# Windowed and compressed top-8 attention with an FP8-rounded matmul and residual

A Trainium2 kernel in Tile, and a series of changes to it. Each change is traced through the code, then its result is given.

The loop over `s` is a software pipeline over 256 units, each of them one 128-row chunk and two heads. A unit passes through `queries`, `normalize`, key transposes, `scores`, `weigh`, `settle`, probability transposes, `values` and `to_output` in that order, over six steps. `chunk_prep` and `chunk_eight` are generators that two `steps()` calls a step advance by one yield each. PSUM's eight banks are shared out as two `pp`, two `qp`, two for `sc`, one `ctx` and one `out`. Semaphores follow from the tile accesses, and `tc.manual_schedule()` keeps each engine's instructions in code order.

## The inputs

The reference program's inputs, by name, type and shape:

~~~text
L0_attn_hidden_states: float32 [4, 1024, 512]
L0_attn_Wq: float32 [512, 2048]
L0_attn_bq: float32 [2048]
L0_attn_Wcmp: float32 [512, 1]
L0_attn_bcmp: float32 [1]
L0_attn_Wk: float32 [512, 128]
L0_attn_bk: float32 [128]
L0_attn_Wv: float32 [512, 128]
L0_attn_bv: float32 [128]
L0_attn_Wlk: float32 [512, 2048]
L0_attn_blk: float32 [2048]
L0_attn_Wlv: float32 [512, 2048]
L0_attn_blv: float32 [2048]
L0_attn_qn_w: float32 [128]
L0_attn_kn_w: float32 [128]
L0_attn_Wo: float32 [2048, 512]
L0_attn_bo: float32 [512]
L0_ffn_input2: float32 [512, 512]
L0_ffn_scale: float32 []
L0_ffn_scale1: float32 []
~~~

## The kernel

This version passes the check below.

~~~python
import math
from contextlib import ExitStack
import numpy as np
import concourse.bass as bass
import concourse.tile as tile
from concourse import mybir
from concourse.bass import ds, ts
from concourse.masks import make_identity
from concourse._compat import with_exitstack
F32 = mybir.dt.float32
BF16 = mybir.dt.bfloat16
U32 = mybir.dt.uint32
AF = mybir.ActivationFunctionType
ALU = mybir.AluOpType
AX = mybir.AxisListType
P = 128
D = 128
RATIO = 4
ROPE = 64
HALF = ROPE // 2
BLK = 32
NB = P // BLK
EPS_LN = 1e-5
EPS_RMS = 1e-6
NEG = -1e30
TAKEN = 3e38
TAKEN_FROM = 1e38
FP8_MIN_NORMAL = 2.0**-6
FP8_OVERFLOW = 1.1 * 2.0**119
@with_exitstack
def kernel_body(
    ctx: ExitStack,
    tc: tile.TileContext,
    hidden: bass.AP,
    Wq: bass.AP,
    bq: bass.AP,
    Wcmp: bass.AP,
    bcmp: bass.AP,
    Wk: bass.AP,
    bk: bass.AP,
    Wv: bass.AP,
    bv: bass.AP,
    Wlk: bass.AP,
    blk: bass.AP,
    Wlv: bass.AP,
    blv: bass.AP,
    qn_w: bass.AP,
    kn_w: bass.AP,
    Wo: bass.AP,
    bo: bass.AP,
    input2: bass.AP,
    scale: bass.AP,
    scale1: bass.AP,
    rope: bass.AP,
    rows: bass.AP,
    out: bass.AP,
):
    nc = tc.nc
    B, S, HID = hidden.shape
    NH = Wq.shape[1] // D
    KK = HID // P
    NCH = S // P
    NU = NH // 2
    NE = P // RATIO
    NT = B * NCH
    NN = NT * NU
    assert S // RATIO <= 2 * P and NU == 8 and HID == 512
    const = ctx.enter_context(tc.tile_pool(name="const", bufs=1))
    work = ctx.enter_context(tc.tile_pool(name="work", bufs=2))
    dram = ctx.enter_context(tc.tile_pool(name="dram", bufs=2, space=bass.MemoryType.DRAM))
    psum = ctx.enter_context(tc.tile_pool(name="psum", bufs=2, space=bass.MemoryType.PSUM))
    def blocks(v):
        return v.rearrange("p (b i) -> p b i", i=BLK)
    def scratch(name, shape=(P, 512), dtype=F32):
        return work.tile(list(shape), dtype, tag="scratch", name=name, bufs=2)
    def pp(name):
        return psum.tile([P, 512], F32, tag="pp", name=name, bufs=2)
    ctx.enter_context(tc.manual_schedule())
    x_tiles, angles = {}, {}
    def load_x(t, purpose):
        b, c = divmod(t, NCH)
        xt = work.tile([P, HID], F32, tag="x", name=f"x_{purpose}_{t}")
        nc.sync.dma_start(xt, hidden[b, ts(c, P), :])
        x_tiles[purpose, t] = xt
    def load_angles(t):
        c = t % NCH
        cs = work.tile([P, ROPE], F32, tag="cs", name=f"cs_{t}")
        nc.sync.dma_start(cs, rope[ts(c, P), :])
        cse = work.tile([NE, ROPE], F32, tag="cse", name=f"cse_{t}")
        nc.sync.dma_start(
            cse, rope.rearrange("(n r) f -> n r f", r=RATIO)[ts(c, NE), RATIO - 1, :]
        )
        angles[t] = (cs, cse)
    wqk_sb = [const.tile([P, KK, 512], F32, name=f"wqk_{u}") for u in range(NU)]
    wlv_sb = [const.tile([P, KK, 256], F32, name=f"wlv_{u}") for u in range(NU)]
    wo_sb = [const.tile([P, 2, HID], F32, name=f"wo_{u}") for u in range(NU)]
    def load_wqk(u, engine):
        for i, w in enumerate((Wq, Wlk)):
            engine.dma_start(
                wqk_sb[u][:, :, ts(i, 256)], w[:, ts(u, 256)].rearrange("(k p) n -> p k n", p=P)
            )
    def load_wlv(u, engine):
        engine.dma_start(wlv_sb[u], Wlv[:, ts(u, 256)].rearrange("(k p) n -> p k n", p=P))
    def load_wo(u, engine):
        engine.dma_start(wo_sb[u], Wo[ts(u, 256), :].rearrange("(h p) n -> p h n", p=P))
    load_x(0, "norm")
    load_wqk(0, nc.sync)
    load_x(1, "norm")
    load_angles(0)
    wkv_sb = const.tile([P, KK, 2 * D + 1], F32, name="wkv_sb")
    nc.sync.dma_start(wkv_sb[:, :, 0:D], Wk.rearrange("(k p) n -> p k n", p=P))
    nc.sync.dma_start(wkv_sb[:, :, D : 2 * D], Wv.rearrange("(k p) n -> p k n", p=P))
    load_wlv(0, nc.sync)
    load_wqk(1, nc.sync)
    load_angles(1)
    load_wlv(1, nc.sync)
    load_wqk(2, nc.sync)
    load_wlv(2, nc.sync)
    with nc.allow_non_contiguous_dma(reason="512 words once"):
        nc.scalar.dma_start(
            wkv_sb[:, :, 2 * D : 2 * D + 1], Wcmp.rearrange("(k p) o -> p k o", p=P)
        )
    bias_f = work.tile([P, 1024], F32, tag="probT", name="bias_f", bufs=1)[0:BLK, 0:512]
    nc.vector.memset(bias_f, 0.0)
    nc.scalar.dma_start(bias_f[0:NU, 0:256], bq.rearrange("(u n) -> u n", u=NU))
    nc.scalar.dma_start(bias_f[0:NU, 256:512], blk.rearrange("(u n) -> u n", u=NU))
    bkv_sb = const.tile([NE, 2 * D], F32, name="bkv_sb")
    nc.scalar.dma_start(bkv_sb[:, 0:D], bk.partition_broadcast(NE))
    nc.scalar.dma_start(bkv_sb[:, D : 2 * D], bv.partition_broadcast(NE))
    norm_w = const.tile([P, 2, D], F32, name="norm_w")
    nc.scalar.dma_start(norm_w[:, 0, :], qn_w.partition_broadcast(P))
    nc.scalar.dma_start(norm_w[:, 1, :], kn_w.partition_broadcast(P))
    blv_n = work.tile([P, 2, P], F32, tag="cT", name="blv_n", bufs=1)[0:NH, 0, :]
    nc.scalar.dma_start(blv_n, blv.rearrange("(h d) -> h d", h=NH))
    bcmp_sb = const.tile([P, 1], F32, name="bcmp_sb")
    nc.scalar.dma_start(bcmp_sb, bcmp.partition_broadcast(P))
    scales = const.tile([P, 2], F32, name="scales")
    nc.scalar.dma_start(scales[:, 0:1], scale.partition_broadcast(P))
    nc.scalar.dma_start(scales[:, 1:2], scale1.partition_broadcast(P))
    nhalf = const.tile([P, 4], F32, name="nhalf")
    nc.vector.memset(nhalf, -0.5)
    logits = const.tile([P, BLK], F32, name="logits")
    nc.vector.memset(logits, 0.0)
    picks = const.tile([P, NE], F32, name="picks")
    ident = const.tile([P, P], F32, name="ident")
    make_identity(nc, ident)
    inv = const.tile([P, 1], F32, name="inv")
    bias_b = const.tile([P, 512], BF16, name="bias_b")
    nc.vector.memset(bias_b, 0.0)
    sel = const.tile([P, NU], BF16, name="sel")
    mask_b = const.tile([P, 2 * P + NE], BF16, name="mask_b")
    bo_sb = const.tile([P, HID], F32, name="bo_sb")
    blvT = const.tile([P, NH], F32, name="blvT")
    def small_constants():
        nc.vector.tensor_scalar(
            norm_w[:, 0, :], norm_w[:, 0, :], 1.0 / math.sqrt(D), None, ALU.mult
        )
        part = work.tile([P, 1024], F32, tag="probB", name="part", bufs=1).bitcast(BF16)
        part = part[0:BLK, 0:512]
        nc.vector.tensor_copy(bias_b[0:BLK, :], bias_f)
        nc.vector.tensor_tensor(bias_f, bias_f, bias_b[0:BLK, :], ALU.subtract)
        nc.vector.tensor_copy(part, bias_f)
        nc.vector.tensor_copy(bias_b[BLK : 2 * BLK, :], part)
        nc.vector.tensor_tensor(bias_f, bias_f, part, ALU.subtract)
        nc.vector.tensor_copy(bias_b[2 * BLK : 3 * BLK, :], bias_f)
        nc.vector.tensor_tensor(
            sel, ident[:, 0:NU], ident[:, BLK : BLK + NU], ALU.add
        )
        nc.vector.tensor_tensor(
            sel, sel, ident[:, 2 * BLK : 2 * BLK + NU], ALU.add
        )
    def pick_tokens():
        nc.gpsimd.memset(picks, 1.0)
        for base, step, mult in ((0, -RATIO, 1), (RATIO - 1, RATIO, -1)):
            nc.gpsimd.affine_select(
                out=picks,
                in_=picks,
                compare_op=ALU.is_ge,
                fill=0.0,
                base=base,
                pattern=[[step, NE]],
                channel_multiplier=mult,
            )
    def masks():
        mask_f = scratch("mask_f")
        nc.gpsimd.memset(mask_f[:, 0 : 2 * P + NE], 0.0)
        for cols, step, base, mult in (
            (ds(0, P), 1, 0, -1),
            (ds(P, P), -1, 0, 1),
            (ds(2 * P, NE), -RATIO, 1 - RATIO, 1),
        ):
            n = NE if step == -RATIO else P
            nc.gpsimd.affine_select(
                out=mask_f[:, cols],
                in_=mask_f[:, cols],
                compare_op=ALU.is_ge,
                fill=NEG,
                base=base,
                pattern=[[step, n]],
                channel_multiplier=mult,
            )
        nc.vector.tensor_copy(mask_b, mask_f[:, 0 : 2 * P + NE])
    def late_constants():
        nc.scalar.dma_start(bo_sb, bo.partition_broadcast(P))
        nc.vector.tensor_tensor(inv, scales[:, 0:1], scales[:, 1:2], ALU.mult)
        nc.vector.reciprocal(inv, inv)
        bp = pp("blvT_ps")
        nc.tensor.transpose(bp[:, 0:NH], blv_n, ident[:NH, :NH])
        nc.scalar.activation(blvT, bp[:, 0:NH], AF.Copy, scale=0.5)
    def quantize(dst, src, scalar, tag, m=None):
        v = scratch(f"qv_{tag}") if tag[0] == "x" else src
        if m is None:
            m = scratch(f"qm_{tag}")
        nc.vector.tensor_scalar(v, src, scalar, None, ALU.mult)
        nc.vector.tensor_scalar(
            m.bitcast(U32), v.bitcast(U32), 0x7F800000, None, ALU.bitwise_and
        )
        nc.vector.tensor_scalar(m, m, FP8_MIN_NORMAL, 1.5 * 2.0**20, ALU.max, ALU.mult)
        nc.gpsimd.tensor_tensor(v, v, m, ALU.add)
        yield
        nc.gpsimd.tensor_tensor(v, v, m, ALU.subtract)
        yield
        nc.gpsimd.tensor_scalar(m, v, FP8_OVERFLOW, 0.0, ALU.mult, ALU.mult)
        yield
        nc.gpsimd.tensor_tensor(dst, v, m, ALU.add)
        yield
    w2_sb = const.tile([P, KK, HID], BF16, name="w2_sb")
    w2_raw = [wo_sb[NU // 2 + k][:, 0, :] for k in range(KK)]
    def round_w2():
        for k in range(KK):
            spare = wo_sb[NU // 2 + k][:, 1, :]
            yield from quantize(w2_sb[:, k, :], w2_raw[k], scales[:, 1:2], f"w2_{k}", spare)
    def rstd_of(ss, n, mul, eps, name):
        r = work.tile([P, 4], F32, tag="rstd", name=name, bufs=4)
        r = r[: ss.shape[0], 0:n]
        nc.gpsimd.tensor_scalar(r, ss, mul, eps, ALU.mult, ALU.add)
        nc.gpsimd.tensor_tensor(r, r, nhalf[: ss.shape[0], 0:n], ALU.pow)
        return r
    def square_sum(acc, src, name):
        junk = work.tile([P, D], BF16, tag="junk", name=f"junk_{name}", bufs=1)
        nc.scalar.activation(junk[: src.shape[0]], src, AF.Square, accum_out=acc)
    def rotate(th, cs, nh, a, name):
        p = th.shape[0]
        a = a.rearrange("p (h t f) -> p h t f", h=nh, t=2)
        bb = work.tile([P, 4, 2, HALF], F32, tag="ropeb", name=f"rb_{name}", bufs=1)
        bb = bb[:p, 0:nh]
        x12 = th[:, :, 0:ROPE].rearrange("p h (t f) -> p h t f", t=2)
        def wide(v):
            return v.unsqueeze(1).unsqueeze(1).to_broadcast([p, nh, 2, HALF])
        nc.gpsimd.tensor_tensor(bb, x12, wide(cs[:, HALF:ROPE]), ALU.mult)
        nc.vector.tensor_tensor(a, x12, wide(cs[:, 0:HALF]), ALU.mult)
        nc.vector.tensor_tensor(x12[:, :, 0, :], a[:, :, 0, :], bb[:, :, 1, :], ALU.subtract)
        nc.vector.tensor_tensor(x12[:, :, 1, :], a[:, :, 1, :], bb[:, :, 0, :], ALU.add)
    entries = {}
    chunks = {}
    def chunk_prep(t):
        b, c = divmod(t, NCH)
        xt = x_tiles.pop(("norm", t))
        if c == 0:
            entries[b] = (
                work.tile([P, 2 * P], F32, tag="ckT", name=f"ckT_{b}"),
                work.tile([P, 2, D], F32, tag="cv", name=f"cv_{b}"),
            )
        ckT, cv = entries[b]
        st = work.tile([P, 8], F32, tag="lnst", name=f"lnst_{t}")
        nc.vector.bn_stats(st[:, 0:6], xt)
        nc.vector.bn_aggr(st[:, 6:8], st[:, 0:6])
        r = rstd_of(st[:, 7:8], 1, 1.0, EPS_LN, f"lnr_{t}")
        yield "A0"
        if c == 0:
            nc.gpsimd.memset(cv, 0.0)
        yield "B0"
        xn = scratch(f"xn_{t}")
        nc.vector.tensor_scalar(xn, xt, st[:, 6:7], r, ALU.subtract, ALU.mult)
        yield "A1"
        yield "B1"
        xp = pp(f"xp_{t}")
        for k in range(KK):
            nc.tensor.transpose(xp[:, ts(k, P)], xn[:, ts(k, P)], ident)
        yield "A2"
        xnT = work.tile([P, KK, P], F32, tag="xnT", name=f"xnT_{t}")
        nc.scalar.copy(xnT.rearrange("p k s -> p (k s)"), xp)
        chunks[t] = xnT
        yield "B2"
        yp = pp(f"yp_{t}")
        for k in range(KK):
            nc.tensor.matmul(
                yp[:, 0 : 2 * D + 1],
                xnT[:, k, :],
                wkv_sb[:, k, :],
                start=(k == 0),
                stop=(k == KK - 1),
            )
        yield "A3"
        y = scratch(f"y_{t}")[:, 0 : 2 * D + 1]
        nc.scalar.copy(y[:, 0 : 2 * D], yp[:, 0 : 2 * D])
        nc.gpsimd.memset(y[:, 2 * D : 2 * D + 1], 1.0)
        nc.vector.tensor_scalar(
            logits[:, 0:1], yp[:, 2 * D : 2 * D + 1], bcmp_sb, None, ALU.add
        )
        row = work.tile([P, 2, BLK], F32, tag="row", name=f"row_{t}", bufs=1)
        red = work.tile([P, BLK // RATIO], F32, tag="red", name=f"red_{t}", bufs=1)
        nc.vector.transpose(row[:, 0, :], logits)
        fours = row[:, 0, :].rearrange("p (n r) -> p n r", r=RATIO)
        nc.vector.tensor_reduce(red, fours, AX.X, ALU.max)
        nc.vector.tensor_tensor(
            fours, fours, red.unsqueeze(2).to_broadcast([P, BLK // RATIO, RATIO]), ALU.subtract
        )
        nc.scalar.activation(row[:, 0, :], row[:, 0, :], AF.Exp)
        yield "B3"
        yield "A4"
        spread_w = work.tile([P, NE], F32, tag="spread", name=f"spread_{t}", bufs=1)
        nc.vector.transpose(row[:, 1, :], row[:, 0, :])
        nc.vector.tensor_scalar(spread_w, picks, row[:, 1, 0:1], None, ALU.mult)
        yield "B4"
        ep = pp(f"ep_{t}")
        nc.tensor.matmul(ep[0:NE, 0 : 2 * D + 1], spread_w, y, start=True, stop=True)
        yield "A5"
        total = work.tile([NE, 1], F32, tag="total", name=f"total_{t}", bufs=1)
        kv = work.tile([NE, 2, D], F32, tag="kv", name=f"kv_{t}", bufs=1)
        nc.vector.reciprocal(total, ep[0:NE, 2 * D : 2 * D + 1])
        nc.vector.scalar_tensor_tensor(
            kv.rearrange("p h d -> p (h d)"),
            ep[0:NE, 0 : 2 * D],
            total,
            bkv_sb,
            ALU.mult,
            ALU.add,
        )
        yield "B5"
        g, o = divmod(c * NE, P)
        nc.scalar.copy(cv[o : o + NE, g, :], kv[:, 1, :])
        ess = work.tile([NE, 1], F32, tag="ess", name=f"ess_{t}", bufs=1)
        square_sum(ess, kv[:, 0, :], f"e{t}")
        er = rstd_of(ess, 1, 1.0 / D, EPS_RMS, f"er_{t}")
        ck = kv[:, 0:1, :]
        yield "A6"
        yield "B6"
        nc.vector.scalar_tensor_tensor(
            ck[:, 0, :], ck[:, 0, :], er, norm_w[0:NE, 1, :], ALU.mult, ALU.mult
        )
        ra = work.tile([NE, ROPE], F32, tag="ra_e", name=f"ra_e{t}", bufs=1)
        rotate(ck, angles[t][1], 1, ra, f"e{t}")
        yield "A7"
        yield "B7"
        cp = pp(f"cp_{t}")
        nc.tensor.transpose(cp[:, 0:NE], ck[:, 0, :], ident[:NE, :NE])
        yield "A8"
        nc.vector.tensor_copy(ckT[:, ts(c, NE)], cp[:, 0:NE])
        yield "B8"
    def chunk_eight(t):
        xt, xnT = x_tiles["sum", t], chunks[t]
        x8 = work.tile([P, KK * P], BF16, tag="x8", name=f"x8_{t}", bufs=1)
        src = xnT.rearrange("p k s -> p (k s)")
        yield from quantize(x8, src, scales[:, 0:1], f"x_{t}")
        fp = pp(f"fp_{t}")
        for k in range(KK):
            nc.tensor.matmul(
                fp, x8[:, ts(k, P)], w2_sb[:, k, :], start=(k == 0), stop=(k == KK - 1)
            )
        yield
        f = scratch(f"f_{t}")
        nc.vector.scalar_tensor_tensor(f, fp, inv, bo_sb, ALU.mult, ALU.add)
        nc.gpsimd.tensor_tensor(xt, xt, f, ALU.add)
    units = {}
    def place(n):
        return divmod(n, NU)
    def queries(n):
        t, u = place(n)
        xnT = chunks[t]
        qp = psum.tile([P, 512], F32, tag="qp", name=f"qp_{n}")
        for k in range(KK):
            nc.tensor.matmul(qp, xnT[:, k, :], wqk_sb[u][:, k, :], start=(k == 0), stop=False)
        nc.tensor.matmul(
            qp, sel[:, u : u + 1].to_broadcast([P, P]), bias_b, start=False, stop=True
        )
        ss = work.tile([P, 4], F32, tag="ss", name=f"ss_{n}")
        units[n] = {"qp": qp, "ss": ss}
    def squares(n, heads):
        w = units[n]
        for i in heads:
            square_sum(w["ss"][:, i : i + 1], w["qp"][:, ts(i, D)], f"{n}_{i}")
    def spread(n):
        w = units[n]
        w["r"] = rstd_of(w["ss"], 4, 1.0 / D, EPS_RMS, f"r_{n}")
    def normalize(n):
        t, u = place(n)
        w = units[n]
        qp, r = w.pop("qp"), w["r"]
        th = work.tile([P, 4, D], F32, tag="th", name=f"th_{n}", bufs=1)
        for i in range(4):
            nc.vector.scalar_tensor_tensor(
                th[:, i, :],
                qp[:, ts(i, D)],
                r[:, i : i + 1],
                norm_w[:, i // 2, :],
                ALU.mult,
                ALU.mult,
            )
        thb = work.tile([P, NB, 2, 2 * BLK], F32, tag="thb", name=f"thb_{n}", bufs=1)
        spare = thb.rearrange("p b t x -> p (b t x)")[:, 0 : 4 * ROPE]
        rotate(th, angles[t][0], 4, spare, f"{n}")
        w["th"], w["thb"] = th, thb
    def by_dma(n):
        return NU <= n < NN - 1
    def turn_keys_here(n):
        w = units[n]
        th = w.pop("th")
        w.pop("thb")
        w["tq"] = tq = pp(f"tq_{n}")
        for i in range(4):
            nc.tensor.transpose(tq[:, ts(i, P)], th[:, i, :], ident)
    def keep_keys(n):
        w = units[n]
        tq = w.pop("tq").rearrange("p (t g a i) -> p t g a i", t=2, g=2, a=NB)
        qT, lkT = key_tiles(n)
        nc.scalar.copy(qT.rearrange("p a (i g) -> p g a i", g=2), tq[:, 0])
        nc.vector.tensor_copy(lkT.rearrange("p a (g i) -> p g a i", g=2), tq[:, 1])
    def key_tiles(n):
        w = units[n]
        qT = work.tile([P, NB, 2 * BLK], F32, tag="qT", name=f"qT_{n}", bufs=3)
        lkT = work.tile([P, NB, 2 * BLK], F32, tag="lkT", name=f"lkT_{n}", bufs=NU + 3)
        w["qT"], w["lkT"] = qT.rearrange("p a (i g) -> p (a i) g", g=2), lkT
        return qT, lkT
    def turn_keys(n):
        w = units[n]
        th = w.pop("th").rearrange("p g (b i) -> p b g i", i=BLK)
        thb = w.pop("thb")
        nc.vector.transpose(
            thb[:, :, 0, :].rearrange("p b (i g) -> p b g i", g=2), th[:, :, 0:2, :]
        )
        nc.vector.transpose(
            thb[:, :, 1, :].rearrange("p b (g i) -> p b g i", g=2), th[:, :, 2:4, :]
        )
        turned = dram.tile([NB, NB, BLK, 4 * BLK], F32, tag="qk", name=f"qk_{n}")
        for a in range(NB):
            nc.sync.dma_start(
                turned[a].rearrange("b j x -> j b x"),
                thb[ds(a * BLK, BLK)].rearrange("p b t x -> p b (t x)"),
            )
        w["turned"] = turned
    def fetch_keys(n):
        w = units[n]
        turned = w.pop("turned").rearrange("a b j (t x) -> t (b j) a x", t=2)
        for tile_, of in zip(key_tiles(n), (0, 1)):
            nc.sync.dma_start(tile_, turned[of])
    def values_of(n):
        t, u = place(n)
        xnT = chunks[t]
        vp = pp(f"vp_{n}")
        for k in range(KK):
            nc.tensor.matmul(
                vp[:, 0:256],
                xnT[:, k, :],
                wlv_sb[u][:, k, :],
                start=(k == 0),
                stop=(k == KK - 1),
            )
        units[n]["vp"] = vp
    def keep_values(n):
        w = units[n]
        lv = work.tile([P, 2, D], F32, tag="lv", name=f"lv_{n}", bufs=NU + 2)
        nc.scalar.copy(lv.rearrange("p h d -> p (h d)"), w.pop("vp")[:, 0:256])
        w["lv"] = lv
    probs = [work.tile([P, 512], F32, name=f"prob_{h}", bufs=1) for h in range(2)]
    def columns(n):
        t, _ = place(n)
        c = t % NCH
        lo = 0 if c else P
        m = (c + 1) * NE
        return c, m, ds(lo, 2 * P - lo), ds(2 * P, m)
    def scores(n, h):
        t, _ = place(n)
        c, m, loc, spa = columns(n)
        w = units[n]
        qT, lkT = w["qT"], w["lkT"]
        ckT, _ = entries[t // NCH]
        if not h:
            w["sc"] = psum.tile([P, 2, 512], F32, tag="sc", name=f"sc_{n}", bufs=1)
        sc = w["sc"][:, h, :]
        q = qT[:, :, h]
        if c:
            nc.tensor.matmul(
                blocks(sc[:, 0:P]),
                q,
                units[n - NU]["lkT"][:, :, ds(h * BLK, BLK)],
                start=True,
                stop=True,
            )
        nc.tensor.matmul(
            blocks(sc[:, P : 2 * P]), q, lkT[:, :, ds(h * BLK, BLK)], start=True, stop=True
        )
        nc.tensor.matmul(sc[:, spa], q, ckT[:, 0:m], start=True, stop=True)
    def weigh(n):
        c, m, loc, spa = columns(n)
        w = units[n]
        sc = w.pop("sc")
        top = work.tile([P, 2, 8], F32, tag="top", name=f"top_{n}")
        neg = work.tile([P, 2, 2], F32, tag="neg", name=f"neg_{n}")
        tot = work.tile([P, 2, 2], F32, tag="tot", name=f"tot_{n}")
        taken = work.tile([P, 2, 2 * P], BF16, tag="taken", name=f"taken_{n}", bufs=1)
        if n % (NU * NCH) == 0:
            for prob in probs:
                nc.gpsimd.memset(prob[:, 2 * P + NE : 4 * P], 0.0)
        for h in range(2):
            nc.vector.tensor_tensor_reduce(
                sc[:, h, loc],
                sc[:, h, loc],
                mask_b[:, loc],
                -1.0,
                TAKEN,
                ALU.add,
                ALU.min,
                neg[:, h, 0:1],
            )
        last = sc[:, :, ds(2 * P + m - NE, NE)]
        nc.vector.tensor_tensor(
            last,
            last,
            mask_b[:, 2 * P : 2 * P + NE].unsqueeze(1).to_broadcast([P, 2, NE]),
            ALU.add,
        )
        for h in range(2):
            nc.vector.max(top[:, h, :], sc[:, h, spa])
        nc.vector.tensor_scalar(neg[:, :, 1], top[:, :, 0], -1.0, 1e29, ALU.mult, ALU.min)
        for h in range(2):
            nc.scalar.activation(
                probs[h][:, loc],
                sc[:, h, loc],
                AF.Exp,
                bias=neg[:, h, 0:1],
                scale=-1.0,
                accum_out=tot[:, h, 0:1],
            )
        for h in range(2):
            nc.scalar.activation(probs[h][:, spa], sc[:, h, spa], AF.Exp, bias=neg[:, h, 1:2])
        for h in range(2):
            nc.vector.match_replace(taken[:, h, 0:m], top[:, h, :], sc[:, h, spa], TAKEN)
        w.update(tot=tot, taken=taken)
    def settle(n):
        c, m, loc, spa = columns(n)
        w = units[n]
        tot, taken = w["tot"], w.pop("taken")
        for h in range(2):
            nc.vector.scalar_tensor_tensor(
                probs[h][:, spa],
                taken[:, h, 0:m],
                TAKEN_FROM,
                probs[h][:, spa],
                ALU.is_ge,
                ALU.mult,
                accum_out=tot[:, h, 1:2],
            )
        nc.vector.tensor_scalar(tot, tot, 1e-9, None, ALU.max)
        nc.vector.reciprocal(tot, tot)
        for h in range(2):
            nc.vector.tensor_scalar(
                probs[h][:, spa], probs[h][:, spa], tot[:, h, 1:2], None, ALU.mult
            )
    def settle_window(n):
        _, _, loc, _ = columns(n)
        tot = units[n].pop("tot")
        for h in range(2):
            nc.scalar.mul(probs[h][:, loc], probs[h][:, loc], tot[:, h, 0:1])
    def parts_of(n):
        c, m, _, _ = columns(n)
        return range(0 if c else 1, 3 if m <= P else 4)
    def of_heads(tile_, n):
        g = 2 * len(parts_of(n))
        return tile_[:, 0 : NB * g * BLK].rearrange("p (b g i) -> p b g i", g=g, i=BLK)
    def turn(n):
        parts = parts_of(n)
        g = len(parts)
        pb = work.tile([P, 1024], F32, tag="probB", name=f"probB_{n}", bufs=1)
        pb = of_heads(pb, n)
        for h in range(2):
            prob = probs[h]
            nc.vector.transpose(
                pb[:, :, ds(h * g, g), :],
                prob[:, parts[0] * P : (parts[-1] + 1) * P].rearrange(
                    "p (g b i) -> p b g i", b=NB, i=BLK
                ),
            )
        turned = dram.tile([P, 1024], F32, tag="pr", name=f"pr_{n}")
        turned = turned[:, 0 : NB * 2 * g * BLK]
        nc.sync.dma_start(turned, pb.rearrange("p b g i -> p (b g i)"))
        units[n]["pr"] = turned
    def turn_here(n):
        w, parts = units[n], parts_of(n)
        g = len(parts)
        w["tp"] = []
        for h in range(2):
            prob = probs[h]
            if h and g == 2:
                tp = tp[:, g * P :]
            else:
                tp = pp(f"tp_{n}_{h}")
            for i in range(g):
                nc.tensor.transpose(tp[:, ts(i, P)], prob[:, ts(parts[i], P)], ident)
            w["tp"].append(tp[:, 0 : g * P])
    def keep_turned(n):
        w, g = units[n], len(parts_of(n))
        probT = work.tile([P, 1024], F32, tag="probT", name=f"probT_{n}", bufs=1)
        probT = of_heads(probT, n)
        for h, tp in enumerate(w.pop("tp")):
            (nc.vector.tensor_copy if h else nc.scalar.copy)(
                probT[:, :, ds(h * g, g), :],
                tp.rearrange("p (g a i) -> p a g i", a=NB, i=BLK),
            )
        w["probT"] = probT
    def fetch(n):
        probT = work.tile([P, 1024], F32, tag="probT", name=f"probT_{n}", bufs=1)
        probT = of_heads(probT, n)
        turned = units[n].pop("pr").rearrange("(a j) (b x) -> b j a x", a=NB, b=NB)
        for b in range(NB):
            nc.sync.dma_start(
                probT[ds(b * BLK, BLK)].rearrange("j a g i -> j a (g i)"), turned[b]
            )
        units[n]["probT"] = probT
    def values(n):
        t, _ = place(n)
        _, cv = entries[t // NCH]
        w, parts = units[n], parts_of(n)
        cp = psum.tile([P, 2, P], F32, tag="ctx", name=f"cp_{n}", bufs=1)
        probT = w.pop("probT")
        for h in range(2):
            for i in parts:
                if i < 2:
                    v = (w if i else units[n - NU])["lv"][:, h, :]
                else:
                    v = cv[:, i - 2, :]
                nc.tensor.matmul(
                    blocks(cp[:, h, :]),
                    v,
                    probT[:, :, h * len(parts) + i - parts[0], :],
                    start=(i == parts[0]),
                    stop=(i == parts[-1]),
                )
        w["cp"] = cp
    def keep_context(n):
        _, u = place(n)
        w = units[n]
        cT = work.tile([P, 2, P], F32, tag="cT", name=f"cT_{n}", bufs=1)
        cp = w.pop("cp")
        for h in range(2):
            nc.scalar.activation(
                cT[:, h, :],
                cp[:, h, :],
                AF.Identity,
                bias=blvT[:, 2 * u + h : 2 * u + h + 1],
                scale=0.5,
            )
        w["cT"] = cT
    outs = {}
    def to_output(n):
        t, u = place(n)
        b, c = divmod(t, NCH)
        if u == 0:
            outs[t] = psum.tile([P, HID], F32, tag="out", name=f"op_{t}", bufs=1)
        op, cT = outs[t], units[n].pop("cT")
        for h in range(2):
            nc.tensor.matmul(
                op,
                cT[:, h, :],
                wo_sb[u][:, h, :],
                start=(u == 0 and h == 0),
                stop=(u == NU - 1 and h == 1),
            )
        if u == NU - 1:
            xt = x_tiles.pop(("sum", t))
            nc.vector.tensor_tensor(xt, xt, op, ALU.add)
            nc.sync.dma_start(out[b, ts(c, P), :], xt)
    running = []
    def steps(n=1):
        for g in running:
            for _ in range(n):
                next(g, None)
    def until(g, step):
        for at in g:
            if at == step:
                break
    def for_unit(n, *todo):
        if 0 <= n < NN:
            for f, *more in todo:
                f(n, *more)
    first, rounding = chunk_prep(0), round_w2()
    until(first, "A1")
    until(first, "B2")
    small_constants()
    pick_tokens()
    masks()
    for s in range(-3, NN + 2):
        t, u = place(s)
        if s == -2 or u == 7 and 0 <= t and t + 2 < NT:
            running = [*running[-2:], chunk_prep(t + 2)]
        if u == 3 and 0 <= t < NT:
            load_x(t, "sum")
        if u == 6 and 0 <= t < NT:
            running = [*running[-2:], chunk_eight(t)]
        if u == 4 and 0 <= t and t + 2 < NT:
            load_x(t + 2, "norm")
        for_unit(s, (scores, 0), (scores, 1))
        for_unit(s - 2, (keep_context,))
        for_unit(s, (weigh,))
        for_unit(s + 3, (queries,))
        if s + 2 < NU:
            for_unit(s + 2, (turn_keys_here,))
        for_unit(s, (settle,))
        if s < 0:
            until(first, ("B3", "B4", "B6")[s + 3])
        steps()
        for_unit(s + 3, (squares, (0, 1, 2, 3)), (spread,))
        if s + 2 < NU:
            for_unit(s + 2, (keep_keys,))
        for_unit(s, (settle_window,))
        for_unit(s - 2, (to_output,))
        steps()
        if by_dma(s):
            turn(s)
        if s == -1:
            until(first, "B7")
        for_unit(s + 1, (values_of,))
        if s == -1:
            until(first, "B8")
        if not by_dma(s):
            for_unit(s, (turn_here,))
        for_unit(s + 3, (normalize,))
        for_unit(s - 1, (values,))
        if by_dma(s):
            fetch(s)
        else:
            for_unit(s, (keep_turned,))
        if s + 3 >= NU:
            for_unit(s + 3, (turn_keys,), (fetch_keys,))
        for_unit(s + 1, (keep_values,))
        if s < NU:
            if s == -1:
                late_constants()
                for k in range(KK):
                    nc.scalar.dma_start(w2_raw[k], input2[ts(k, P), :])
            if 0 <= s < KK:
                for _ in range(4):
                    next(rounding, None)
            if 3 <= s + 6 < NU:
                load_wqk(s + 6, nc.scalar)
            if 3 <= s + 4 < NU:
                load_wlv(s + 4, nc.scalar)
            if 0 <= s + 1 < NU:
                load_wo(s + 1, nc.scalar)
        if u == 6 and 0 <= t and t + 2 < NT:
            load_angles(t + 2)
        units.pop(s - 1 - NU, None)
_INS = [
    "L0_attn_hidden_states", "L0_attn_Wq", "L0_attn_bq", "L0_attn_Wcmp", "L0_attn_bcmp",
    "L0_attn_Wk", "L0_attn_bk", "L0_attn_Wv", "L0_attn_bv", "L0_attn_Wlk", "L0_attn_blk",
    "L0_attn_Wlv", "L0_attn_blv", "L0_attn_qn_w", "L0_attn_kn_w", "L0_attn_Wo", "L0_attn_bo",
    "L0_ffn_input2", "L0_ffn_scale", "L0_ffn_scale1",
]
_OUTS = [((4, 1024, 512), "float32")]
def _constants(seq):
    freq = np.float32(1.0) / np.float32(10000.0) ** (
        np.arange(HALF, dtype=np.float32) * np.float32(2.0 / ROPE)
    )
    ang = np.arange(seq, dtype=np.float32)[:, None] * freq[None, :]
    rope = np.concatenate([np.cos(ang), np.sin(ang)], axis=1).astype(np.float32)
    r = np.arange(P) % 32
    rows = [(r // 3 == s) for s in range(3)] + [(r % 3 == k) for k in range(3)]
    return {"rope": rope, "rows": np.stack(rows, axis=1).astype(np.float32)}
def kernel(**inputs):
    import concourse.bacc as _bacc
    from concourse.bass_utils import run_bass_kernel_spmd as _run
    nc = _bacc.Bacc("TRN2", target_bir_lowering=False, num_devices=1)
    given = {name: np.ascontiguousarray(inputs[name]).reshape(np.shape(inputs[name]) or (1,)) for name in _INS}
    given.update(_constants(given[_INS[0]].shape[1]))
    arrays, args = {}, []
    for name, a in given.items():
        arrays[f"in_{name}_dram"] = a
        args.append(
            nc.dram_tensor(
                f"in_{name}_dram", a.shape, mybir.dt.from_np(a.dtype), kind="ExternalInput"
            ).ap()
        )
    for i, (shape, dtype) in enumerate(_OUTS):
        dt = mybir.dt.from_np(np.dtype(dtype))
        args.append(nc.dram_tensor(f"out_{i}_dram", shape, dt, kind="ExternalOutput").ap())
    with tile.TileContext(nc) as tc:
        kernel_body(tc, *args)
    r = _run(nc, [arrays], core_ids=[0])
    return r.results[0]["out_0_dram"]
~~~

## The check

Each version is built for the chip and then run in the instruction-level simulator with its race detector on. The run must end, and the outputs must be finite and agree with the reference within bounds. A version can fail by a data race (a PSUM bank conflict among them), a semaphore race, a deadlock, NaN or inf, wrong values, a read of memory that it has not written, or a refusal by the build. The simulator fills memory that was never written with NaN and refuses most reads of bytes that still belong to an earlier tile. Tile gives a tile its slot at its first write; tiles of one tag take their slots in the order in which the code first writes them, while other ready work may be reordered; a deadlock over slots is found when the kernel is built.

## Change 1, to the kernel above

~~~diff
--- before.py
+++ after.py
@@ -207,6 +207,21 @@
         bp = pp("blvT_ps")
         nc.tensor.transpose(bp[:, 0:NH], blv_n, ident[:NH, :NH])
         nc.scalar.activation(blvT, bp[:, 0:NH], AF.Copy, scale=0.5)
+    first_row = {}
+    def load_first_row(u):
+        row = work.tile([P, 1024], F32, tag="probB", name=f"first_row_{u}", bufs=1)[:, 0:512]
+        for i, w in enumerate((Wq, Wlk)):
+            nc.sync.dma_start(row[:, ts(i, 256)], w[0, ts(u, 256)].partition_broadcast(P))
+        first_row[u] = row
+    def fold_first_row(u):
+        w = wqk_sb[u]
+        nc.vector.tensor_tensor(
+            w, w, first_row.pop(u).unsqueeze(1).to_broadcast([P, KK, 512]), ALU.subtract
+        )
+        for i, bias in enumerate((bq, blk)):
+            nc.sync.dma_start(
+                w[0:1, 0, ts(i, 256)], bias[ts(u, 256)].partition_broadcast(1)
+            )
     def quantize(dst, src, scalar, tag, m=None):
         v = scratch(f"qv_{tag}") if tag[0] == "x" else src
         if m is None:
@@ -249,6 +264,7 @@
             return v.unsqueeze(1).unsqueeze(1).to_broadcast([p, nh, 2, HALF])
         nc.gpsimd.tensor_tensor(bb, x12, wide(cs[:, HALF:ROPE]), ALU.mult)
         nc.vector.tensor_tensor(a, x12, wide(cs[:, 0:HALF]), ALU.mult)
+        yield
         nc.vector.tensor_tensor(x12[:, :, 0, :], a[:, :, 0, :], bb[:, :, 1, :], ALU.subtract)
         nc.vector.tensor_tensor(x12[:, :, 1, :], a[:, :, 1, :], bb[:, :, 0, :], ALU.add)
     entries = {}
@@ -270,16 +286,25 @@
         if c == 0:
             nc.gpsimd.memset(cv, 0.0)
         yield "B0"
+        off = work.tile([P, 2], F32, tag="off", name=f"off_{t}")
+        nc.gpsimd.tensor_scalar(off[:, 0:1], st[:, 6:7], -1.0, None, ALU.mult)
+        nc.scalar.activation(
+            xt, xt, AF.Identity, bias=off[:, 0:1], scale=1.0, accum_out=off[:, 1:2]
+        )
+        nc.gpsimd.tensor_scalar(off[:, 1:2], off[:, 1:2], 1.0 / HID, None, ALU.mult)
+        yield "A1"
         xn = scratch(f"xn_{t}")
-        nc.vector.tensor_scalar(xn, xt, st[:, 6:7], r, ALU.subtract, ALU.mult)
-        yield "A1"
+        nc.vector.tensor_scalar(xn, xt, off[:, 1:2], r, ALU.subtract, ALU.mult)
         yield "B1"
         xp = pp(f"xp_{t}")
         for k in range(KK):
             nc.tensor.transpose(xp[:, ts(k, P)], xn[:, ts(k, P)], ident)
         yield "A2"
-        xnT = work.tile([P, KK, P], F32, tag="xnT", name=f"xnT_{t}")
-        nc.scalar.copy(xnT.rearrange("p k s -> p (k s)"), xp)
+        xnT = work.tile([P, KK + 1, P], F32, tag="xnT", name=f"xnT_{t}")
+        nc.scalar.copy(xnT[:, 0:KK, :].rearrange("p k s -> p (k s)"), xp)
+        if t:
+            nc.scalar.copy(xnT[:, KK, :], xp[:, 0:P])
+            nc.vector.memset(xnT[0:1, KK, :], 1.0)
         chunks[t] = xnT
         yield "B2"
         yp = pp(f"yp_{t}")
@@ -340,7 +365,8 @@
             ck[:, 0, :], ck[:, 0, :], er, norm_w[0:NE, 1, :], ALU.mult, ALU.mult
         )
         ra = work.tile([NE, ROPE], F32, tag="ra_e", name=f"ra_e{t}", bufs=1)
-        rotate(ck, angles[t][1], 1, ra, f"e{t}")
+        for _ in rotate(ck, angles[t][1], 1, ra, f"e{t}"):
+            pass
         yield "A7"
         yield "B7"
         cp = pp(f"cp_{t}")
@@ -351,7 +377,7 @@
     def chunk_eight(t):
         xt, xnT = x_tiles["sum", t], chunks[t]
         x8 = work.tile([P, KK * P], BF16, tag="x8", name=f"x8_{t}", bufs=1)
-        src = xnT.rearrange("p k s -> p (k s)")
+        src = xnT[:, 0:KK, :].rearrange("p k s -> p (k s)")
         yield from quantize(x8, src, scales[:, 0:1], f"x_{t}")
         fp = pp(f"fp_{t}")
         for k in range(KK):
@@ -370,10 +396,17 @@
         xnT = chunks[t]
         qp = psum.tile([P, 512], F32, tag="qp", name=f"qp_{n}")
         for k in range(KK):
-            nc.tensor.matmul(qp, xnT[:, k, :], wqk_sb[u][:, k, :], start=(k == 0), stop=False)
-        nc.tensor.matmul(
-            qp, sel[:, u : u + 1].to_broadcast([P, P]), bias_b, start=False, stop=True
-        )
+            nc.tensor.matmul(
+                qp,
+                xnT[:, k if k or not t else KK, :],
+                wqk_sb[u][:, k, :],
+                start=(k == 0),
+                stop=(t > 0 and k == KK - 1),
+            )
+        if not t:
+            nc.tensor.matmul(
+                qp, sel[:, u : u + 1].to_broadcast([P, P]), bias_b, start=False, stop=True
+            )
         ss = work.tile([P, 4], F32, tag="ss", name=f"ss_{n}")
         units[n] = {"qp": qp, "ss": ss}
     def squares(n, heads):
@@ -384,7 +417,6 @@
         w = units[n]
         w["r"] = rstd_of(w["ss"], 4, 1.0 / D, EPS_RMS, f"r_{n}")
     def normalize(n):
-        t, u = place(n)
         w = units[n]
         qp, r = w.pop("qp"), w["r"]
         th = work.tile([P, 4, D], F32, tag="th", name=f"th_{n}", bufs=1)
@@ -399,8 +431,12 @@
             )
         thb = work.tile([P, NB, 2, 2 * BLK], F32, tag="thb", name=f"thb_{n}", bufs=1)
         spare = thb.rearrange("p b t x -> p (b t x)")[:, 0 : 4 * ROPE]
-        rotate(th, angles[t][0], 4, spare, f"{n}")
+        w["rotation"] = rotate(th, angles[place(n)[0]][0], 4, spare, f"{n}")
+        next(w["rotation"])
         w["th"], w["thb"] = th, thb
+    def end_rotation(n):
+        for _ in units[n].pop("rotation"):
+            pass
     def by_dma(n):
         return NU <= n < NN - 1
     def turn_keys_here(n):
@@ -703,20 +739,22 @@
         for_unit(s - 2, (keep_context,))
         for_unit(s, (weigh,))
         for_unit(s + 3, (queries,))
-        if s + 2 < NU:
-            for_unit(s + 2, (turn_keys_here,))
+        if s + 1 < NU:
+            for_unit(s + 1, (turn_keys_here,))
         for_unit(s, (settle,))
+        for_unit(s + 2, (normalize,))
         if s < 0:
             until(first, ("B3", "B4", "B6")[s + 3])
         steps()
         for_unit(s + 3, (squares, (0, 1, 2, 3)), (spread,))
-        if s + 2 < NU:
-            for_unit(s + 2, (keep_keys,))
+        if s + 1 < NU:
+            for_unit(s + 1, (keep_keys,))
         for_unit(s, (settle_window,))
         for_unit(s - 2, (to_output,))
         steps()
         if by_dma(s):
             turn(s)
+        for_unit(s + 2, (end_rotation,))
         if s == -1:
             until(first, "B7")
         for_unit(s + 1, (values_of,))
@@ -724,15 +762,18 @@
             until(first, "B8")
         if not by_dma(s):
             for_unit(s, (turn_here,))
-        for_unit(s + 3, (normalize,))
         for_unit(s - 1, (values,))
         if by_dma(s):
             fetch(s)
         else:
             for_unit(s, (keep_turned,))
-        if s + 3 >= NU:
-            for_unit(s + 3, (turn_keys,), (fetch_keys,))
+        if s + 2 >= NU:
+            for_unit(s + 2, (turn_keys,), (fetch_keys,))
         for_unit(s + 1, (keep_values,))
+        if 0 <= s < NU:
+            fold_first_row(s)
+        if 0 <= s + 1 < NU:
+            load_first_row(s + 1)
         if s < NU:
             if s == -1:
                 late_constants()
~~~

The change folds the first row and the biases `bq` and `blk` into `wqk_sb` for later chunks, re-centres `xt`, and splits the rotation in two around a `yield`, with `normalize` one step later. Two things are to be checked: whether `queries` reads each `wqk_sb[u]` unfolded for `t` 0 and folded afterwards, and whether the single `ropeb` slot is free whenever a `rotate` first writes its `bb`.

`queries(s + 3)` runs in step `s`, so unit `u` of chunk 0 reads `wqk_sb[u]` in step u − 3. `fold_first_row(s)` rewrites that tile at the end of step u, and unit u + 8 reads it in step u + 5. Unfolded for `t` 0 and folded afterwards holds.

`ropeb` has `bufs=1`. In step 5 `normalize(7)` writes its `bb` and stops at the `yield`; only `end_rotation(7)` issues the two VectorE readers. `chunk_prep(1)` joins in step −2 and advances two yields a step, so step 4 leaves it at "B6". The first `steps()` of step 5 issues its whole `rotate` ahead of `end_rotation(7)`.

GpSimd's write of the chunk's `bb` waits for the slot, and the chunk's `ALU.subtract` waits for that write. The slot waits for unit 7's readers, which stand behind that subtract: `tc.manual_schedule()` keeps code order, and VectorE's queue is strict FIFO (the Trainium skill, PSUM — Partial Sum Buffer). The circle closes. The `lkT` copy of `keep_keys(6)` is stuck there too, so `tq` and `vp` of unit 6 deny `turn_here(5)` a `pp` slot.

Verdict: it deadlocks.

Result: the version deadlocked.

~~~text
DeadlockException: Deadlock detected!
Tile tp_5_0_1013 (needed by I-1014, InstMatmult from kernel.py::635) is waiting for a slot of tag 'pp' of pool 'psum' (bufs=2); all of that tag's slots are held by tq_6_960, vp_6_1008.
Tile rb_e1_982 (needed by I-983, InstTensorTensor from kernel.py::265) is waiting for a slot of tag 'ropeb' of pool 'work' (bufs=1); all of that tag's slots are held by rb_7_977.
If the tiles on a line above must be live at the same time, raise bufs= for their tag or give some of them another tag.
  line 827, in kernel: with tile.TileContext(nc) as tc:
~~~

## Change 2, to the kernel above

This one passes the check and is taken as given; a later change starts from it.

~~~diff
--- before.py
+++ after.py
@@ -207,6 +207,21 @@
         bp = pp("blvT_ps")
         nc.tensor.transpose(bp[:, 0:NH], blv_n, ident[:NH, :NH])
         nc.scalar.activation(blvT, bp[:, 0:NH], AF.Copy, scale=0.5)
+    first_row = {}
+    def load_first_row(u):
+        row = work.tile([P, 1024], F32, tag="probB", name=f"first_row_{u}", bufs=1)[:, 0:512]
+        for i, w in enumerate((Wq, Wlk)):
+            nc.sync.dma_start(row[:, ts(i, 256)], w[0, ts(u, 256)].partition_broadcast(P))
+        first_row[u] = row
+    def fold_first_row(u):
+        w = wqk_sb[u]
+        nc.vector.tensor_tensor(
+            w, w, first_row.pop(u).unsqueeze(1).to_broadcast([P, KK, 512]), ALU.subtract
+        )
+        for i, bias in enumerate((bq, blk)):
+            nc.sync.dma_start(
+                w[0:1, 0, ts(i, 256)], bias[ts(u, 256)].partition_broadcast(1)
+            )
     def quantize(dst, src, scalar, tag, m=None):
         v = scratch(f"qv_{tag}") if tag[0] == "x" else src
         if m is None:
~~~

## Change 3, on top of change 2

This one passes the check and is taken as given; a later change starts from it.

~~~diff
--- before.py
+++ after.py
@@ -257,13 +257,13 @@
     def rotate(th, cs, nh, a, name):
         p = th.shape[0]
         a = a.rearrange("p (h t f) -> p h t f", h=nh, t=2)
-        bb = work.tile([P, 4, 2, HALF], F32, tag="ropeb", name=f"rb_{name}", bufs=1)
-        bb = bb[:p, 0:nh]
+        bb = work.tile([p, nh, 2, HALF], F32, tag=f"ropeb{nh}", name=f"rb_{name}", bufs=1)
         x12 = th[:, :, 0:ROPE].rearrange("p h (t f) -> p h t f", t=2)
         def wide(v):
             return v.unsqueeze(1).unsqueeze(1).to_broadcast([p, nh, 2, HALF])
         nc.gpsimd.tensor_tensor(bb, x12, wide(cs[:, HALF:ROPE]), ALU.mult)
         nc.vector.tensor_tensor(a, x12, wide(cs[:, 0:HALF]), ALU.mult)
+        yield
         nc.vector.tensor_tensor(x12[:, :, 0, :], a[:, :, 0, :], bb[:, :, 1, :], ALU.subtract)
         nc.vector.tensor_tensor(x12[:, :, 1, :], a[:, :, 1, :], bb[:, :, 0, :], ALU.add)
     entries = {}
@@ -285,16 +285,25 @@
         if c == 0:
             nc.gpsimd.memset(cv, 0.0)
         yield "B0"
+        off = work.tile([P, 2], F32, tag="off", name=f"off_{t}")
+        nc.gpsimd.tensor_scalar(off[:, 0:1], st[:, 6:7], -1.0, None, ALU.mult)
+        nc.scalar.activation(
+            xt, xt, AF.Identity, bias=off[:, 0:1], scale=1.0, accum_out=off[:, 1:2]
+        )
+        nc.gpsimd.tensor_scalar(off[:, 1:2], off[:, 1:2], 1.0 / HID, None, ALU.mult)
+        yield "A1"
         xn = scratch(f"xn_{t}")
-        nc.vector.tensor_scalar(xn, xt, st[:, 6:7], r, ALU.subtract, ALU.mult)
-        yield "A1"
+        nc.vector.tensor_scalar(xn, xt, off[:, 1:2], r, ALU.subtract, ALU.mult)
         yield "B1"
         xp = pp(f"xp_{t}")
         for k in range(KK):
             nc.tensor.transpose(xp[:, ts(k, P)], xn[:, ts(k, P)], ident)
         yield "A2"
-        xnT = work.tile([P, KK, P], F32, tag="xnT", name=f"xnT_{t}")
-        nc.scalar.copy(xnT.rearrange("p k s -> p (k s)"), xp)
+        xnT = work.tile([P, KK + 1, P], F32, tag="xnT", name=f"xnT_{t}")
+        nc.scalar.copy(xnT[:, 0:KK, :].rearrange("p k s -> p (k s)"), xp)
+        if t:
+            nc.scalar.copy(xnT[:, KK, :], xp[:, 0:P])
+            nc.vector.memset(xnT[0:1, KK, :], 1.0)
         chunks[t] = xnT
         yield "B2"
         yp = pp(f"yp_{t}")
@@ -355,7 +364,8 @@
             ck[:, 0, :], ck[:, 0, :], er, norm_w[0:NE, 1, :], ALU.mult, ALU.mult
         )
         ra = work.tile([NE, ROPE], F32, tag="ra_e", name=f"ra_e{t}", bufs=1)
-        rotate(ck, angles[t][1], 1, ra, f"e{t}")
+        for _ in rotate(ck, angles[t][1], 1, ra, f"e{t}"):
+            pass
         yield "A7"
         yield "B7"
         cp = pp(f"cp_{t}")
@@ -366,7 +376,7 @@
     def chunk_eight(t):
         xt, xnT = x_tiles["sum", t], chunks[t]
         x8 = work.tile([P, KK * P], BF16, tag="x8", name=f"x8_{t}", bufs=1)
-        src = xnT.rearrange("p k s -> p (k s)")
+        src = xnT[:, 0:KK, :].rearrange("p k s -> p (k s)")
         yield from quantize(x8, src, scales[:, 0:1], f"x_{t}")
         fp = pp(f"fp_{t}")
         for k in range(KK):
@@ -385,10 +395,17 @@
         xnT = chunks[t]
         qp = psum.tile([P, 512], F32, tag="qp", name=f"qp_{n}")
         for k in range(KK):
-            nc.tensor.matmul(qp, xnT[:, k, :], wqk_sb[u][:, k, :], start=(k == 0), stop=False)
-        nc.tensor.matmul(
-            qp, sel[:, u : u + 1].to_broadcast([P, P]), bias_b, start=False, stop=True
-        )
+            nc.tensor.matmul(
+                qp,
+                xnT[:, k if k or not t else KK, :],
+                wqk_sb[u][:, k, :],
+                start=(k == 0),
+                stop=(t > 0 and k == KK - 1),
+            )
+        if not t:
+            nc.tensor.matmul(
+                qp, sel[:, u : u + 1].to_broadcast([P, P]), bias_b, start=False, stop=True
+            )
         ss = work.tile([P, 4], F32, tag="ss", name=f"ss_{n}")
         units[n] = {"qp": qp, "ss": ss}
     def squares(n, heads):
@@ -399,7 +416,6 @@
         w = units[n]
         w["r"] = rstd_of(w["ss"], 4, 1.0 / D, EPS_RMS, f"r_{n}")
     def normalize(n):
-        t, u = place(n)
         w = units[n]
         qp, r = w.pop("qp"), w["r"]
         th = work.tile([P, 4, D], F32, tag="th", name=f"th_{n}", bufs=1)
@@ -414,8 +430,12 @@
             )
         thb = work.tile([P, NB, 2, 2 * BLK], F32, tag="thb", name=f"thb_{n}", bufs=1)
         spare = thb.rearrange("p b t x -> p (b t x)")[:, 0 : 4 * ROPE]
-        rotate(th, angles[t][0], 4, spare, f"{n}")
+        w["rotation"] = rotate(th, angles[place(n)[0]][0], 4, spare, f"{n}")
+        next(w["rotation"])
         w["th"], w["thb"] = th, thb
+    def end_rotation(n):
+        for _ in units[n].pop("rotation"):
+            pass
     def by_dma(n):
         return NU <= n < NN - 1
     def turn_keys_here(n):
@@ -718,20 +738,22 @@
         for_unit(s - 2, (keep_context,))
         for_unit(s, (weigh,))
         for_unit(s + 3, (queries,))
-        if s + 2 < NU:
-            for_unit(s + 2, (turn_keys_here,))
+        if s + 1 < NU:
+            for_unit(s + 1, (turn_keys_here,))
         for_unit(s, (settle,))
+        for_unit(s + 2, (normalize,))
         if s < 0:
             until(first, ("B3", "B4", "B6")[s + 3])
         steps()
         for_unit(s + 3, (squares, (0, 1, 2, 3)), (spread,))
-        if s + 2 < NU:
-            for_unit(s + 2, (keep_keys,))
+        if s + 1 < NU:
+            for_unit(s + 1, (keep_keys,))
         for_unit(s, (settle_window,))
         for_unit(s - 2, (to_output,))
         steps()
         if by_dma(s):
             turn(s)
+        for_unit(s + 2, (end_rotation,))
         if s == -1:
             until(first, "B7")
         for_unit(s + 1, (values_of,))
@@ -739,15 +761,18 @@
             until(first, "B8")
         if not by_dma(s):
             for_unit(s, (turn_here,))
-        for_unit(s + 3, (normalize,))
         for_unit(s - 1, (values,))
         if by_dma(s):
             fetch(s)
         else:
             for_unit(s, (keep_turned,))
-        if s + 3 >= NU:
-            for_unit(s + 3, (turn_keys,), (fetch_keys,))
+        if s + 2 >= NU:
+            for_unit(s + 2, (turn_keys,), (fetch_keys,))
         for_unit(s + 1, (keep_values,))
+        if 0 <= s < NU:
+            fold_first_row(s)
+        if 0 <= s + 1 < NU:
+            load_first_row(s + 1)
         if s < NU:
             if s == -1:
                 late_constants()
~~~

## Change 4, to the kernel above

~~~diff
--- before.py
+++ after.py
@@ -603,7 +603,7 @@
         probT = work.tile([P, 1024], F32, tag="probT", name=f"probT_{n}", bufs=1)
         probT = of_heads(probT, n)
         for h, tp in enumerate(w.pop("tp")):
-            (nc.vector.tensor_copy if h else nc.scalar.copy)(
+            nc.scalar.copy(
                 probT[:, :, ds(h * g, g), :],
                 tp.rearrange("p (g a i) -> p a g i", a=NB, i=BLK),
             )
@@ -683,6 +683,9 @@
         if 0 <= n < NN:
             for f, *more in todo:
                 f(n, *more)
+    warm = pp("warm")
+    for _ in range(12):
+        nc.tensor.matmul(warm, bias_b[:, 0:P], bias_b, start=True, stop=True)
     first, rounding = chunk_prep(0), round_w2()
     until(first, "A1")
     until(first, "B2")
@@ -695,7 +698,7 @@
             running = [*running[-2:], chunk_prep(t + 2)]
         if u == 3 and 0 <= t < NT:
             load_x(t, "sum")
-        if u == 6 and 0 <= t < NT:
+        if u == 5 and 0 <= t < NT:
             running = [*running[-2:], chunk_eight(t)]
         if u == 4 and 0 <= t and t + 2 < NT:
             load_x(t + 2, "norm")
~~~

The change issues twelve matmuls into a `warm` tile before the first chunk, starts `chunk_eight` at `u == 5`, and makes both `keep_turned` copies on ScalarE. Two things are to be checked: whether the two `pp` slots suffice when `fp` and the chunk's `cp` are open in the same step, and whether `bias_b` is fully written before the `warm` matmuls and rewritten only after them.

`chunk_eight(t)` yields four times in `quantize` and once after the `fp` matmuls. Started at `u == 5`, it writes `fp` in the first `steps()` of `u` 7 and reads it into `f` in the second. A chunk started at the previous `u` 7 reaches "A8" and "B8" in those same two calls: `cp` is written, then copied to `ckT`. `tq` tiles exist only while `s + 2 < NU`, up to step 5. The last `vp` and `tp` were read by `keep_values` and `keep_turned` at the end of the step before, and the next are written after the second `steps()`. `cp` and `fp` are therefore the only open tiles, two in two slots. The two `scratch` slots that `quantize` takes at `u` 5 are free as well: the chunk's `y` was last read by the `ep` matmul at `u` 4 or earlier.

`nc.vector.memset(bias_b, 0.0)` covers all 128 × 512 elements ahead of `warm = pp("warm")`. The twelve matmuls write zeros that nothing reads, and the slot is released after the last of them. `small_constants()` comes later in the code, and its writes to rows 0 to 95 have a write-after-read edge on the matmuls.

Both `keep_turned` copies still precede `keep_values(s + 1)` on ScalarE, so neither waits behind the `vp` copy.

Verdict: it passes the check.

Result: the version passed the check.

## Change 5, on top of change 3

~~~diff
--- before.py
+++ after.py
@@ -359,20 +359,18 @@
         er = rstd_of(ess, 1, 1.0 / D, EPS_RMS, f"er_{t}")
         ck = kv[:, 0:1, :]
         yield "A6"
-        yield "B6"
         nc.vector.scalar_tensor_tensor(
             ck[:, 0, :], ck[:, 0, :], er, norm_w[0:NE, 1, :], ALU.mult, ALU.mult
         )
         ra = work.tile([NE, ROPE], F32, tag="ra_e", name=f"ra_e{t}", bufs=1)
         for _ in rotate(ck, angles[t][1], 1, ra, f"e{t}"):
             pass
-        yield "A7"
-        yield "B7"
+        yield "B6"
         cp = pp(f"cp_{t}")
         nc.tensor.transpose(cp[:, 0:NE], ck[:, 0, :], ident[:NE, :NE])
-        yield "A8"
+        yield "A7"
         nc.vector.tensor_copy(ckT[:, ts(c, NE)], cp[:, 0:NE])
-        yield "B8"
+        yield "B7"
     def chunk_eight(t):
         xt, xnT = x_tiles["sum", t], chunks[t]
         x8 = work.tile([P, KK * P], BF16, tag="x8", name=f"x8_{t}", bufs=1)
@@ -741,24 +739,24 @@
         if s + 1 < NU:
             for_unit(s + 1, (turn_keys_here,))
         for_unit(s, (settle,))
+        for_unit(s, (settle_window,))
         for_unit(s + 2, (normalize,))
+        if by_dma(s):
+            turn(s)
         if s < 0:
             until(first, ("B3", "B4", "B6")[s + 3])
         steps()
         for_unit(s + 3, (squares, (0, 1, 2, 3)), (spread,))
         if s + 1 < NU:
             for_unit(s + 1, (keep_keys,))
-        for_unit(s, (settle_window,))
         for_unit(s - 2, (to_output,))
         steps()
-        if by_dma(s):
-            turn(s)
         for_unit(s + 2, (end_rotation,))
+        if s + 2 >= NU:
+            for_unit(s + 2, (turn_keys,))
         if s == -1:
             until(first, "B7")
         for_unit(s + 1, (values_of,))
-        if s == -1:
-            until(first, "B8")
         if not by_dma(s):
             for_unit(s, (turn_here,))
         for_unit(s - 1, (values,))
@@ -767,7 +765,7 @@
         else:
             for_unit(s, (keep_turned,))
         if s + 2 >= NU:
-            for_unit(s + 2, (turn_keys,), (fetch_keys,))
+            for_unit(s + 2, (fetch_keys,))
         for_unit(s + 1, (keep_values,))
         if 0 <= s < NU:
             fold_first_row(s)
~~~

The change merges stages at the end of `chunk_prep`, leaving `B7` as its last yield, and issues `settle_window`, `turn` and `turn_keys` earlier. Two things are to be checked: whether each `until(first, ...)` stops at a yield still ahead of it, with `ckT` complete before `scores` reads it, and whether `turn` and `turn_keys` read `probs` and `th` only after their final writes.

The yields of `chunk_prep` now end B5, A6, B6, A7, B7. The calls on `first` ask for "A1" and "B2" before the loop, for "B3", "B4" and "B6" in steps −3, −2 and −1, and for "B7" later in step −1. Each lies ahead of the one before. "B7" follows the copy into `ckT`, so chunk 0's 32 columns are issued before `scores` of unit 0 in step 0. Chunk 1 starts in step −2 and spends sixteen yields in eight steps: `cp` is written in the first `steps()` of step 5 and copied in the second, and its `scores` begin in step 8. In step 5 `cp` and the `tq` of unit 6 fill both `pp` slots, and both are read before `values_of(6)` and `turn_here(5)` need theirs.

`probs` is written by `weigh(s)`, `settle(s)` and `settle_window(s)`. All precede `turn(s)`, and the next writer is `weigh(s + 1)`. The last writes of `th` and the last reads of `spare` come from `end_rotation(s + 2)`, directly ahead of `turn_keys(s + 2)`. The tracked edges follow that order.

Verdict: it passes the check.

Result: the version passed the check.
